# A change to a kernel

A Trainium2 kernel in raw Bass. Each change is traced through the code before it is run; then its result is given, and at the end why.

## The inputs

From the reference program:

~~~python
kernel_name = 'mk_sandwich_d1_jaxref_r8_e66c07'
~~~

The reference program's inputs, by name, type and shape:

~~~text
L0_attn_x: float32 [16, 256, 128]
L0_attn_ln_g: float32 [128]
L0_attn_ln_b: float32 [128]
L0_attn_W_h: float32 [128, 512]
L0_attn_b_h: float32 [512]
L0_attn_W_qk: float32 [128, 128]
L0_attn_b_qk: float32 [128]
L0_attn_os_gamma: float32 [4, 128]
L0_attn_os_beta: float32 [4, 128]
L0_attn_rel_emb: float32 [32, 1]
L0_attn_W_out: float32 [256, 128]
L0_attn_b_out: float32 [128]
L0_ffn_w1_w: float32 [512, 128]
L0_ffn_w1_s: float32 [512]
L0_ffn_w2_w: float32 [512, 128]
L0_ffn_w2_s: float32 [512]
L0_ffn_h1_w: float32 [512, 512]
L0_ffn_h1_s: float32 [512]
L0_ffn_h2_w: float32 [512, 512]
L0_ffn_h2_s: float32 [512]
L0_ffn_w3_w: float32 [128, 512]
L0_ffn_w3_s: float32 [128]
~~~

## The kernel

This version passes the check below. Parts that the changes do not touch are left out, as marked.

~~~python
from contextlib import ExitStack
import numpy as np
import concourse.bass as bass
from concourse import mybir
P = 128
DIM = 128
HID = 256
FFN = 512
TOKENS = 4096
ROW = 256
GROUP = 32
CHUNK = 512
CHUNKS = TOKENS // CHUNK
TILES = CHUNK // P
ROWS = CHUNK // ROW
KF = FFN // P
KH = HID // P
BUCKETS = 32
# ... lines 19 to 22 left out
W1, W2, H1, H2, W3 = 0, FFN, 2 * FFN, 2 * FFN + KF * FFN, 2 * FFN + 2 * KF * FFN
FFN_COLS = W3 + KF * DIM
FFN_PIECES = [(W1, H1), (H1, H2), (H2, FFN_COLS)]
WV, WG, WQK, WOUT = 0, HID, 2 * HID, 2 * HID + DIM
ATT_COLS = WOUT + KH * DIM
C_LNG, C_LNB, C_BG, C_BQK, C_GAMMA, C_BETA = 0, 1, 2, 4, 5, 9
C_S1, C_S2, C_SH1, C_SH2, C_S3 = 13, 17, 21, 25, 29
# ... lines 30 to 36 stand in the diff
ALU = mybir.AluOpType
ACT = mybir.ActivationFunctionType
AX_X = mybir.AxisListType.X
def build(nc, x, att_w, ffn_w, vectors, bias_v, b_out, rel_emb, one_hot, own_keys, identity, out):
    ctx = ExitStack()
    with ctx:
        def sb(name, shape, dt=F32):
            return ctx.enter_context(nc.sbuf_tensor(name, shape, dt))
        def sem(name):
            return ctx.enter_context(nc.semaphore(name))
        att = sb("att", [P, ATT_COLS])
        att_hi = sb("att_hi", [P, WOUT], F32R)
        att_lo = sb("att_lo", [P, WOUT], F32R)
        ffn = sb("ffn", [P, FFN_COLS])
        ffn_hi = sb("ffn_hi", [P, FFN_COLS], F32R)
        ffn_lo = sb("ffn_lo", [P, FFN_COLS], F32R)
        vec = sb("vec", [P, VEC_COLS])
        ident = sb("ident", [P, P])
        hot = sb("hot", [BUCKETS, GROUP * GROUP])
        own_key = sb("own_key", [P, GROUP])
        rel = sb("rel", [BUCKETS, 1])
        rel_wide = sb("rel_wide", [BUCKETS, P])
# ... lines 59 to 75 left out
        x_in = sb("x_in", [P, TILES, DIM])
        x_res = sb("x_res", [P, TILES, DIM])
        x_norm = sb("x_norm", [P, TILES, DIM])
        x_norm_b = sb("x_norm_b", [P, TILES, DIM])
        x_hat = sb("x_hat", [P, TILES, DIM])
# ... lines 81 to 93 left out
        x1 = sb("x1", [P, TILES, DIM])
        x1_hat = sb("x1_hat", [P, TILES, DIM])
        x1_res = sb("x1_res", [P, TILES, DIM])
        x1t_hi = sb("x1t_hi", [P, CHUNK], F32R)
        x1t_lo = sb("x1t_lo", [P, CHUNK], F32R)
# ... lines 99 to 102 left out
        h0_hi = sb("h0_hi", [P, KF, CHUNK], F32R)
        h0_lo = sb("h0_lo", [P, KF, CHUNK], F32R)
        gelu_t = sb("gelu_t", [P, KF, CHUNK])
        att_g = gelu_t[:, 0:2, :].rearrange("p m n -> p (m n)")[:, 0:WOUT]
        g1_hi = sb("g1_hi", [P, KF, CHUNK], F32R)
        g1_lo = sb("g1_lo", [P, KF, CHUNK], F32R)
        g2_hi, g2_lo = h0_hi, h0_lo
# ... lines 110 to 126 stand in the diff
            sem("consts_set"), sem("att_scaled"), sem("att_rounded"), sem("att_split"))
        lnb_set, bias_ps, bias_added, bias_split = sem("lnb_set"), sem("bias_ps"), sem("bias_added"), sem("bias_split")
        rel_wide_set, rel_ps, rel_set, gqk_set = sem("rel_wide_set"), sem("rel_ps"), sem("rel_set"), sem("gqk_set")
        ffn_rounded, ffn_split, lo_summed, lo_ps, lo_total_set, lo_flag_set = (
            sem("ffn_rounded"), sem("ffn_split"), sem("lo_summed"), sem("lo_ps"), sem("lo_total_set"),
            sem("lo_flag_set"))
        bn_done = {n: sem(f"bn_done_{n}") for n in bn}
        mv_done = {n: sem(f"mv_done_{n}") for n in bn}
        arg_done = {n: sem(f"arg_done_{n}") for n in bn}
        rstd_done = {n: sem(f"rstd_done_{n}") for n in bn}
        x_normed, x_hat_set, norm_b_set = sem("x_normed"), sem("x_hat_set"), sem("norm_b_set")
        xt_ps, xt_hi_set, xt_lo_set = sem("xt_ps"), sem("xt_hi_set"), sem("xt_lo_set")
        qk_ps, v_ps, gate_ps = sem("qk_ps"), sem("v_ps"), sem("gate_ps")
        qk_set, v_set, gate_set = sem("qk_set"), sem("v_set"), sem("gate_set")
        lin_k_head, quad_heads, lin_q_head = sem("lin_k_head"), sem("quad_heads"), sem("lin_q_head")
        lin_k_ps, lin_k_set, kv_ps, kv_set = sem("lin_k_ps"), sem("lin_k_set"), sem("kv_ps"), sem("kv_set")
        sim_ps, sim_biased, attn_set = sem("sim_ps"), sem("sim_biased"), sem("attn_set")
        mix_ps, gated_set = sem("mix_ps"), sem("gated_set")
        proj_ps, y_att_set, y_hat_set, x1_set, x1_hat_set = (
            sem("proj_ps"), sem("y_att_set"), sem("y_hat_set"), sem("x1_set"), sem("x1_hat_set"))
        x1_kept, x1t_ps, x1t_hi_set, x1t_lo_set = (
            sem("x1_kept"), sem("x1t_ps"), sem("x1t_hi_set"), sem("x1t_lo_set"))
        w1_ps, w2_ps, silu_set = sem("w1_ps"), sem("w2_ps"), sem("silu_set")
        h0_set, h0_hi_set, h0_lo_set = sem("h0_set"), sem("h0_hi_set"), sem("h0_lo_set")
        h1_ps, g1_hi_set, g1_lo_set = sem("h1_ps"), sem("g1_hi_set"), sem("g1_lo_set")
        h2_ps, g2_hi_set, g2_lo_set = sem("h2_ps"), sem("g2_hi_set"), sem("g2_lo_set")
        w3_ps, z_set, z_tok_ps, z_hat_set, out_ready = (
            sem("w3_ps"), sem("z_set"), sem("z_tok_ps"), sem("z_hat_set"), sem("out_ready"))
# ... lines 155 to 158 left out
        def cols(t):
            return slice(t * P, (t + 1) * P)
        def flat(buffer):
# ... lines 162 to 172 stand in the diff
            def load_residual(i):
                if follows_another(i):
                    sp.wait_ge(x1_set, i)
                sp.dma_start(x_res[:, :, :], x_chunks[i]).then_inc(res_loaded, 16)
            def store(f):
# ... lines 178 to 191 stand in the diff
                load_x(i + 2)
                store(i - 1)
            load_residual(CHUNKS - 2)
            store(CHUNKS - 3)
            load_residual(CHUNKS - 1)
            store(CHUNKS - 2)
            for f, (s, tiles, b) in HALVES:
                sp.wait_ge(out_ready, f + 1)
                sp.dma_start(out_chunks[CHUNKS - 1][:, tiles[0]:tiles[-1] + 1, :],
                             y_out[:, tiles[0]:tiles[-1] + 1, :]).then_inc(out_free, 16)
            sp.wait_ge(out_free, 16 * (CHUNKS + 2))
        @block.tensor
        def _(pe):
            def turn_x_hat(i):
                pe.wait_ge(x_hat_set, i + 1)
                for t in range(TILES):
                    last = pe.transpose(bank[B_TURN][:, cols(t)], x_hat[:, t, :], ident[:, :])
                last.then_inc(xt_ps, 1)
            def project_qk(i, after_projection=True):
                pe.wait_ge(xt_hi_set, i + 1)
                pe.wait_ge(xt_lo_set, i + 1)
                if after_projection and follows_another(i):
                    pe.wait_ge(y_att_set, i)
                ps = bank[B_TOK][:, :]
                w = slice(WQK, WQK + DIM)
                pe.matmul(ps, att_hi[:, w], xt_hi[:, :], start=True, stop=False)
                pe.matmul(ps, att_hi[:, w], xt_lo[:, :], start=False, stop=False)
                pe.matmul(ps, att_lo[:, w], xt_hi[:, :], start=False, stop=True).then_inc(qk_ps, 1)
            def project_v(i, tiles=range(TILES)):
                w = slice(WV, WV + HID)
                for t in tiles:
                    ps = bank[B_V[t // 2]][:, (t % 2) * HID:(t % 2 + 1) * HID]
                    pe.matmul(ps, xt_hi[:, cols(t)], att_hi[:, w], start=True, stop=False)
                    pe.matmul(ps, xt_lo[:, cols(t)], att_hi[:, w], start=False, stop=False)
                    pe.matmul(ps, xt_hi[:, cols(t)], att_lo[:, w], start=False, stop=False)
                    last = pe.matmul(ps, ones_r[:, :], bias_rows[:, :], start=False, stop=True)
                    if t % 2:
                        last.then_inc(v_ps, 1)
# ... lines 230 to 241 left out
            def similarities(i):
                pe.wait_ge(quad_heads, i + 1)
                pe.wait_ge(gate_set, KH * i + 1)
                for t in range(TILES):
                    last = pe.matmul(bank[B_SIM][:, cols(t)], head_t[:, QUAD_K, cols(t)],
                                     head_t[:, QUAD_Q, cols(t)], start=True, stop=True)
                last.then_inc(sim_ps, 1)
            def keys_values(i):
                pe.wait_ge(lin_k_set, i + 1)
# ... lines 251 to 257 left out
            def mix(i):
                pe.wait_ge(attn_set, i + 1)
                for k in range(KH):
# ... lines 261 to 263 left out
                    if k == 0:
                        pe.wait_ge(kv_set, i + 1)
                        pe.wait_ge(lin_q_head, i + 1)
                    for r in range(ROWS):
                        last = pe.matmul(bank[B_GATE[k]][:, r * ROW:(r + 1) * ROW],
                                         lin_kv[:, r, k * P:(k + 1) * P],
                                         head_t[:, LIN_Q, r * ROW:(r + 1) * ROW],
                                         start=False, stop=(r == ROWS - 1))
                    last.then_inc(mix_ps, 1)
            def project_out(i):
                pe.wait_ge(gated_set, KH * i + KH)
                for t in range(TILES):
                    for k in range(KH):
                        last = pe.matmul(bank[B_TOK][:, cols(t)], gated_t[:, k, cols(t)],
                                         att[:, WOUT + k * DIM:WOUT + (k + 1) * DIM],
                                         start=(k == 0), stop=(k == KH - 1))
# ... lines 280 to 287 stand in the diff
                pe.matmul(ps, ffn_hi[:, w], hi, start=start, stop=False)
# ... lines 289 to 297 stand in the diff
                        if m >= 2 and at == W2:
# ... lines 299 to 329 stand in the diff
                    pe.wait_ge(g2_hi_set, KF * f + k + 1)
                    pe.wait_ge(g2_lo_set, KF * f + k + 1)
                    last = weigh(bank[b0 + B_LAST][:, s], W3 + k * DIM, g2_hi[:, k, s], g2_lo[:, k, s],
                                 k == 0, k == KF - 1, with_lo)
                if KF - 1 in blocks:
                    last.then_inc(w3_ps, 1)
            def turn_z(f, tiles, to_bank):
                pe.wait_ge(z_set, f + 1)
                for t in tiles:
                    last = pe.transpose(bank[to_bank][:, cols(t)], z_t[:, cols(t)], ident[:, :])
                last.then_inc(z_tok_ps, 1)
# ... lines 341 to 352 stand in the diff
                      start=True, stop=True).then_inc(bias_ps, 1)
            for k in range(KH + 1):
                last = pe.matmul(bank[B_BIAS][:, HID + k:HID + k + 1], att[:, WG + k * P:WG + (k + 1) * P],
                                 col(C_LNB), start=True, stop=True)
# ... lines 357 to 377 stand in the diff
            keys_values(1)
            mix(1)
            pe.wait_ge(lo_summed, len(FFN_PIECES))
            pe.matmul(bank[0][0:1, 0:len(FFN_PIECES)], ones[:, :], lo_sums[:, :],
                      start=True, stop=True).then_inc(lo_ps, 1)
            turn_x1_hat(0)
            def steps(with_lo):
                def ffn_and_attention(i, ahead):
                    f = i - 1
                    pe.wait_ge(x1t_hi_set, f + 1)
                    pe.wait_ge(x1t_lo_set, f + 1)
                    gated_layer(f, with_lo)
                    project_out(i)
                    first_hidden_layer(f, with_lo)
# ... lines 392 to 431 stand in the diff
            has_lo = pe.value_load(lo_flag[0:1, 0:1], min_val=0, max_val=1)
            with pe.If(has_lo):
                steps(True)
# ... lines 435 to 437 left out
        def _(act):
            def activations_qk(i):
                act.wait_ge(qk_ps, i + 1)
                act.activation(qk_t[:, :], bank[B_TOK][:, :], ACT.Silu,
                               bias=bias_gqk[:, KH:KH + 1]).then_inc(qk_set, 1)
# ... lines 443 to 447 left out
            def copy_keys(i):
                act.wait_ge(lin_k_ps, i + 1)
                act.copy(flat(lin_k), bank[B_TURN][:, :]).then_inc(lin_k_set, 1)
# ... lines 451 to 455 left out
            def round_x_hat(i):
                act.wait_ge(xt_ps, i + 1)
                act.copy(xt_hi[:, :], bank[B_TURN][:, :]).then_inc(xt_hi_set, 1)
            def scale_kv(i):
                act.wait_ge(kv_ps, i + 1)
                act.mul(flat(lin_kv), bank[B_KV][:, :], 1.0 / ROW).then_inc(kv_set, 1)
            def round_ffn(p):
                a, b = FFN_PIECES[p]
                act.wait_ge(ffn_in[p], 16)
                act.copy(ffn_hi[:, a:b], ffn[:, a:b]).then_inc(ffn_rounded, 1)
            def sum_ffn_low(p):
                a, b = FFN_PIECES[p]
                act.wait_ge(ffn_split, p + 1)
                act.activation(ffn[:, a:b], ffn_lo[:, a:b].bitcast(F32), ACT.Abs,
# ... lines 470 to 476 stand in the diff
                    act.wait_ge(w1_ps, KF * f + m + 1)
                    act.activation(silu_t[:, m, s], bank[b0 + 2 * m % 4][:, s], ACT.Silu,
                                   scale=col(C_S1 + m)).then_inc(silu_set, 1)
            def gelus(f, ps_done, scale, hi, hi_set, part=WHOLE):
                s, tiles, b0 = part
                for m in range(KF):
# ... lines 483 to 485 left out
                    act.activation(hi[:, m, s], bank[b0 + m][:, s], ACT.Gelu,
                                   scale=col(scale + m)).then_inc(hi_set, 1)
            def scale_z(f, part=WHOLE):
                s, tiles, b0 = part
                act.wait_ge(w3_ps, f + 1)
                act.mul(z_t[:, s], bank[b0 + B_LAST][:, s], col(C_S3)).then_inc(z_set, 1)
            act.dma_start(rel[:, :], rel_emb).then_inc(rel_in, 16)
            act.dma_start(hot[:, :], one_hot).then_inc(rel_in, 16)
            act.dma_start(own_key[:, :], own_keys).then_inc(rel_in, 16)
# ... lines 495 to 500 left out
            act.copy(att_hi[:, :], att_g).then_inc(att_rounded, 1)
            round_x_hat(0)
            act.wait_ge(gqk_set, 1)
# ... lines 504 to 514 stand in the diff
            sum_ffn_low(0)
            copy_keys(1)
# ... lines 517 to 524 stand in the diff
                if ahead:
                    round_x_hat(i + 1)
# ... lines 527 to 543 stand in the diff
                gelus(f, h1_ps, C_SH1, g1_hi, g1_hi_set, part)
            for f, part in HALVES:
                gelus(f, h2_ps, C_SH2, g2_hi, g2_hi_set, part)
            for f, part in HALVES:
                scale_z(f, part)
        @block.vector
        def _(dve):
            def statistics(name, i, tile_of, tiles=range(TILES)):
                for t in tiles:
                    last = dve.bn_stats(bn[name][:, t, :], tile_of(t))
                last.then_inc(bn_done[name], 1)
                dve.wait_ge(bn_done[name], i + 1)
                dve.sem_inc(waits_passed, 1)
                for t in tiles:
                    last = dve.bn_aggr(mv[name][:, t, :], bn[name][:, t, :])
                last.then_inc(mv_done[name], 1)
            def normalize(name, to, tile_of, done, root=0, tiles=range(TILES)):
                for t in tiles:
                    last = dve.tensor_scalar(to[:, t, :], tile_of(t), mv[name][:, t, 0:1],
                                             rstd[name][:, root + t:root + t + 1],
                                             ALU.subtract, ALU.mult)
                last.then_inc(done, 1)
            def of(buffer):
                return lambda t: buffer[:, t, :]
# ... lines 568 to 582 stand in the diff
                                  ALU.subtract).then_inc(xt_lo_set, 1)
            def heads(i):
                dve.wait_ge(qk_set, i + 1)
                for h, done in ((LIN_K, lin_k_head), (QUAD_K, None), (QUAD_Q, quad_heads)):
                    last = dve.tensor_scalar(head_t[:, h, :], qk_t[:, :], col(C_GAMMA + h),
                                             col(C_BETA + h), ALU.mult, ALU.add)
                    if done is not None:
                        last.then_inc(done, 1)
            def attention(i):
                dve.wait_ge(sim_ps, i + 1)
                dve.scalar_tensor_tensor(sim_b[:, :, :], bank[B_SIM][:, :].rearrange("p (t q) -> p t q", q=P),
                                         1.0 / GROUP, rel_bias[:, :].unsqueeze(1).broadcast_to([P, TILES, P]),
                                         ALU.mult, ALU.add).then_inc(sim_biased, 1)
                dve.wait_ge(sim_biased, i + 1)
                dve.scalar_tensor_tensor(flat(attn), flat(sim_b), 0.0, flat(sim_b),
                                         ALU.max, ALU.mult).then_inc(attn_set, 1)
            def gate_mix(i):
                for k in range(KH):
                    dve.wait_ge(mix_ps, KH * i + k + 1)
                    dve.tensor_tensor(gated_t[:, k, :], bank[B_GATE[k]][:, :], gate_t[:, k, :],
                                      ALU.mult).then_inc(gated_set, 1)
            def add_x_norm(i):
                dve.wait_ge(proj_ps, i + 1)
                dve.wait_ge(norm_b_set, i + 1)
                dve.tensor_tensor(flat(y_att), bank[B_TOK][:, :], flat(x_norm_b),
                                  ALU.add).then_inc(y_att_set, 1)
                dve.wait_ge(y_att_set, i + 1)
                statistics("att", i, of(y_att))
            def y_normalize(i):
                dve.wait_ge(rstd_done["att"], i + 1)
                normalize("att", y_hat, of(y_att), y_hat_set)
            def add_x(i):
                dve.wait_ge(y_hat_set, i + 1)
                dve.wait_ge(res_loaded, 16 * i + 16)
                if follows_another(i):
                    dve.wait_ge(x1_kept, i)
                dve.tensor_tensor(flat(x1), flat(y_hat), flat(x_res), ALU.add).then_inc(x1_set, 1)
            def x1_statistics(i):
                dve.wait_ge(x1_set, i + 1)
                statistics("x1", i, of(x1))
            def x1_normalize(i):
                dve.wait_ge(rstd_done["x1"], i + 1)
# ... lines 625 to 631 stand in the diff
                def product(m):
                    dve.wait_ge(silu_set, KF * f + m + 1)
                    dve.wait_ge(w2_ps, KF * f + m + 1)
                    dve.scalar_tensor_tensor(h0[:, m, s], bank[b0 + 2 * m % 4 + 1][:, s], col(C_S2 + m),
                                             silu_t[:, m, s], ALU.mult, ALU.mult).then_inc(h0_set, 1)
                def low(m):
                    dve.wait_ge(h0_hi_set, KF * f + m + 1)
                    dve.tensor_tensor(h0_lo[:, m, s], h0[:, m, s], h0_hi[:, m, s].bitcast(F32),
                                      ALU.subtract).then_inc(h0_lo_set, 1)
# ... lines 641 to 645 left out
            def low_gelu(f, m, hi, lo, hi_set, lo_set, part=WHOLE):
                s, tiles, b0 = part
                dve.wait_ge(hi_set, KF * f + m + 1)
                dve.tensor_tensor(lo[:, m, s], gelu_t[:, m, s], hi[:, m, s].bitcast(F32),
                                  ALU.subtract).then_inc(lo_set, 1)
            def z_statistics(f, b=B_TOK, tiles=range(TILES)):
                dve.wait_ge(z_tok_ps, f + 1)
                statistics("ffn", f, of_bank(b), tiles)
            def z_normalize(f, b=B_TOK, tiles=range(TILES)):
                dve.wait_ge(rstd_done["ffn"], f + 1)
                normalize("ffn", z_hat, of_bank(b), z_hat_set, tiles=tiles)
# ... lines 657 to 663 left out
            x_statistics(0)
# ... lines 665 to 668 left out
            last.then_inc(lnb_set, 1)
            dve.wait_ge(rel_in, 48)
            dve.tensor_scalar(rel_wide[:, :], rel[:, 0:1].broadcast_to([BUCKETS, P]), 1.0, None,
# ... lines 672 to 677 stand in the diff
                              ALU.subtract).then_inc(att_split, 1)
            dve.wait_ge(bias_ps, 2)
            dve.wait_ge(bias_in, 32)
# ... lines 681 to 694 stand in the diff
                last = dve.tensor_tensor(rel_picked[:, n * half:(n + 1) * half, :],
                                         bank[B_REL[n]][:, :].rearrange("p (q k) -> p q k", k=GROUP),
                                         own_key[:, :].unsqueeze(1).broadcast_to([P, half, GROUP]), ALU.mult)
# ... lines 698 to 700 left out
            dve.wait_ge(rel_set, 2)
            for g in range(P // GROUP):
# ... lines 703 to 730 stand in the diff
            dve.wait_ge(lo_total_set, 1)
            dve.tensor_scalar(lo_flag[:, :], lo_total[:, :], 0.0, None, ALU.is_gt).then_inc(lo_flag_set, 1)
            def low_gelu1(f, m):
                low_gelu(f, m, g1_hi, g1_lo, g1_hi_set, g1_lo_set)
            def low_gelu2(f, m):
                low_gelu(f, m, g2_hi, g2_lo, g2_hi_set, g2_lo_set)
            def step(i, ahead):
                f = i - 1
                if ahead:
# ... lines 740 to 752 left out
                if ahead:
                    low_x_hat(i + 1)
                    x_normalize(i + 1)
                low_gelu2(f, 0)
                low_gelu2(f, 1)
                x1_normalize(i)
                low_gelu2(f, 2)
# ... lines 760 to 775 stand in the diff
                    for m in range(KF):
                        low_gelu(f, m, hi, lo, hi_set, lo_set, part)
            for f, (s, tiles, b0) in HALVES:
                z_statistics(f, b0 + B_Z, tiles)
            for f, (s, tiles, b0) in HALVES:
                z_normalize(f, b0 + B_Z, tiles)
        @block.gpsimd
        def _(pool):
# ... lines 784 to 786 left out
            def root(name, i, twice=False, tiles=range(TILES)):
                after(mv_done[name], i + 1)
                a, b = tiles[0], tiles[-1] + 1
                last = pool.tensor_scalar(arg[name][:, a:b], mv[name][:, a:b, 1], 1.0, EPS,
                                          ALU.mult, ALU.add)
                if twice:
                    last = pool.tensor_scalar(arg[name][:, TILES:2 * TILES], mv[name][:, :, 1], 1.0 + EPS,
                                              EPS * EPS, ALU.mult, ALU.add)
                    b = 2 * TILES
                last.then_inc(arg_done[name], 1)
# ... lines 797 to 802 stand in the diff
                    pool.wait_ge(y_att_set, i)
                pool.tensor_tensor(x_norm_b[:, :, :], x_norm[:, :, :],
                                   bout[:, :].unsqueeze(1).broadcast_to([P, TILES, DIM]),
                                   ALU.add).then_inc(norm_b_set, 1)
            def lin_q(i):
                after(qk_set, i + 1)
                pool.tensor_scalar(head_t[:, LIN_Q, :], qk_t[:, :], col(C_GAMMA + LIN_Q),
                                   col(C_BETA + LIN_Q), ALU.mult, ALU.add).then_inc(lin_q_head, 1)
            def round_h0(f, part=WHOLE):
                s, tiles, b0 = part
                for m in range(KF):
                    after(h0_set, KF * f + m + 1)
                    pool.tensor_scalar(h0_hi[:, m, s], h0[:, m, s], 1.0, 0.0,
                                       ALU.mult, ALU.add).then_inc(h0_hi_set, 1)
            def keep_x1(f):
                if follows_another(f):
                    pool.wait_ge(out_ready, f)
                after(x1_set, f + 1)
                pool.tensor_scalar(flat(x1_res), flat(x1), 1.0, 0.0, ALU.mult, ALU.add).then_inc(x1_kept, 1)
            def make_out(f):
                pool.wait_ge(z_hat_set, f + 1)
# ... lines 824 to 844 stand in the diff
                if ahead:
                    add_b_out(i + 1)
                    lin_q(i + 1)
                root("ffn", i - 1)
                make_out(i - 1)
                keep_x1(i)
            with pool.Fori(1, CHUNKS - 1) as i:
                step(i, True)
            step(CHUNKS - 1, False)
            for f, part in HALVES:
                round_h0(f, part)
            for f, (s, tiles, b0) in HALVES:
                root("ffn", f, tiles=tiles)
            for f, (s, tiles, b0) in HALVES:
                pool.wait_ge(z_hat_set, f + 1)
                pool.wait_ge(out_free, 16 * CHUNKS)
# ... lines 861 to 873 left out
def _one_hot():
    hot = _bucket_table()[None, :, :] == np.arange(BUCKETS)[:, None, None]
# ... lines 876 to 912 left out
~~~

## The check

Each version is built for the chip and then run in the instruction-level simulator with its race detector on. The run must end, and the outputs must be finite and agree with the reference within bounds. A version can fail by a data race, a semaphore race, a deadlock, NaN or inf, wrong values, a read of memory that it has not written, or a refusal by the build. The simulator fills memory that was never written with NaN and refuses most reads of bytes that still belong to an earlier tile. The race detector takes semaphore waits and drains, with what follows from them, as order. Queue order serves between TensorE's matmuls and transposes, except in the row-tile case below; on another engine it does not order a compute instruction's write after an earlier compute instruction's read, whatever the distance. It also counts as data races, when nothing orders them, two engines on one PSUM bank and 32-partition quadrant, reads included; two matmuls from different row tiles of one tiling mode into one bank and quadrant; and two Pool instructions in which different Q7 cores both read or both write the same 16 partitions, the cores being counted from each operand's start partition. A wait on an engine's compute instruction covers its earlier compute instructions. Most reads of SBUF or PSUM bytes last written under another tensor's name are refused, padding included.

## Change 1, to the kernel above

~~~diff
--- before.py
+++ after.py
@@ -30,7 +30,8 @@
 VEC_COLS = 30
 QUAD_Q, LIN_Q, QUAD_K, LIN_K = range(4)
 WHOLE = (slice(0, CHUNK), range(TILES), 0)
-HALVES = [(CHUNKS - 1 + h, (slice(h * ROW, (h + 1) * ROW), range(2 * h, 2 * h + 2), 4 * h)) for h in range(2)]
+HALVES = [(CHUNKS - 1 + h, (slice(h * ROW, (h + 1) * ROW), range(2 * h, 2 * h + 2), 4 - 4 * h))
+          for h in range(2)]
 F32 = mybir.dt.float32
 F32R = mybir.dt.float32r
 I32 = mybir.dt.int32
@@ -110,17 +111,19 @@
         z_t = sb("z_t", [P, CHUNK])
         z_hat = sb("z_hat", [P, TILES, DIM])
         y_out = sb("y_out", [P, TILES, DIM])
-        bn = {n: sb(f"bn_{n}", [P, TILES, 6]) for n in ("x", "att", "x1", "ffn")}
-        mv = {n: sb(f"mv_{n}", [P, TILES, 2]) for n in ("x", "att", "x1", "ffn")}
-        arg = {n: sb(f"arg_{n}", [P, 2 * TILES]) for n in ("x", "att", "x1", "ffn")}
-        rstd = {n: sb(f"rstd_{n}", [P, 2 * TILES]) for n in ("x", "att", "x1", "ffn")}
+        NORMS = ("x0", "x", "att", "x1", "ffn")
+        bn = {n: sb(f"bn_{n}", [P, TILES, 6]) for n in NORMS}
+        mv = {n: sb(f"mv_{n}", [P, TILES, 2]) for n in NORMS}
+        arg = {n: sb(f"arg_{n}", [P, 2 * TILES]) for n in NORMS}
+        rstd = {n: sb(f"rstd_{n}", [P, 2 * TILES]) for n in NORMS}
         bank = [ctx.enter_context(nc.psum_tensor(f"bank{b}", [P, CHUNK], F32)) for b in range(8)]
         B_LAST, B_V, B_TURN1, B_KV, B_GATE, B_SIM, B_TURN, B_TOK = 0, (1, 2), 3, 5, (4, 5), 4, 6, 7
         B_REL, B_BIAS = (3, 0), 2
-        B_Z = 1
+        B_LAST_Z, B_Z = 3, 1
         vec_in, att_in, x_loaded, res_loaded = sem("vec_in"), sem("att_in"), sem("x_loaded"), sem("res_loaded")
         rel_in, ident_in, bout_in, bias_in = sem("rel_in"), sem("ident_in"), sem("bout_in"), sem("bias_in")
         ffn_in = [sem(f"ffn_in{p}") for p in range(len(FFN_PIECES))]
+        out_w_in = sem("out_w_in")
         out_free = sem("out_free")
         waits_passed = sem("waits_passed")
         consts_set, att_scaled, att_rounded, att_split = (
@@ -162,11 +165,15 @@
             return buffer[:, :, :].rearrange("p t d -> p (t d)")
         def follows_another(i):
             return not (isinstance(i, int) and i == 0)
+        def x_norm_of(i):
+            return ("x", i - 1, x_in) if follows_another(i) else ("x0", 0, x_res)
+        def turn1_bank(i):
+            return B_TURN if isinstance(i, int) and i == CHUNKS - 1 else B_TURN1
         block = ctx.enter_context(nc.Block())
         @block.sync
         def _(sp):
             def load_x(i):
-                if follows_another(i):
+                if follows_another(i) and not (isinstance(i, int) and i == 1):
                     sp.wait_ge(x_hat_set, i)
                     sp.wait_ge(x_normed, i)
                 sp.dma_start(x_in[:, :, :], x_chunks[i]).then_inc(x_loaded, 16)
@@ -178,14 +185,16 @@
                 sp.wait_ge(out_ready, f + 1)
                 sp.dma_start(out_chunks[f], y_out[:, :, :]).then_inc(out_free, 16)
             sp.sem_inc(out_free, 16)
-            load_x(0)
+            load_residual(0)
             sp.dma_start(vec[:, :], vectors).then_inc(vec_in, 16)
-            sp.dma_start(att[:, :], att_w).then_inc(att_in, 16)
+            sp.dma_start(att[:, 0:WOUT], att_w[:, 0:WOUT]).then_inc(att_in, 16)
             sp.dma_start(ident[:, :], identity).then_inc(ident_in, 16)
-            load_residual(0)
-            for p, (a, b) in enumerate(FFN_PIECES):
+            load_x(1)
+            a, b = FFN_PIECES[0]
+            sp.dma_start(ffn[:, a:b], ffn_w[:, a:b]).then_inc(ffn_in[0], 16)
+            sp.dma_start(att[:, WOUT:ATT_COLS], att_w[:, WOUT:ATT_COLS]).then_inc(out_w_in, 16)
+            for p, (a, b) in list(enumerate(FFN_PIECES))[1:]:
                 sp.dma_start(ffn[:, a:b], ffn_w[:, a:b]).then_inc(ffn_in[p], 16)
-            load_x(1)
             load_x(2)
             with sp.Fori(1, CHUNKS - 2) as i:
                 load_residual(i)
@@ -280,8 +289,10 @@
                 last.then_inc(proj_ps, 1)
             def turn_x1_hat(i):
                 pe.wait_ge(x1_hat_set, i + 1)
+                if isinstance(i, int) and i == CHUNKS - 1:
+                    pe.wait_ge(lin_k_set, CHUNKS)
                 for t in range(TILES):
-                    last = pe.transpose(bank[B_TURN1][:, cols(t)], x1_hat[:, t, :], ident[:, :])
+                    last = pe.transpose(bank[turn1_bank(i)][:, cols(t)], x1_hat[:, t, :], ident[:, :])
                 last.then_inc(x1t_ps, 1)
             def weigh(ps, at, hi, lo, start, stop, with_lo):
                 w = slice(at, at + P)
@@ -289,9 +300,9 @@
                 if with_lo:
                     pe.matmul(ps, ffn_lo[:, w], hi, start=False, stop=False)
                 return pe.matmul(ps, ffn_hi[:, w], lo, start=False, stop=stop)
-            def gated_layer(f, with_lo, part=WHOLE):
+            def gated_layer(f, with_lo, part=WHOLE, blocks=range(KF)):
                 s, tiles, b0 = part
-                for m in range(KF):
+                for m in blocks:
                     for at, b, done in ((W1, 2 * m % 4, w1_ps), (W2, 2 * m % 4 + 1, w2_ps)):
                         if m >= 2 and at == W1:
                             pe.wait_ge(silu_set, KF * f + m - 1)
@@ -299,31 +310,33 @@
                             pe.wait_ge(h0_set, KF * f + m - 1)
                         weigh(bank[b0 + b][:, s], at + m * P, x1t_hi[:, s], x1t_lo[:, s], True, True,
                               with_lo).then_inc(done, 1)
-            def hidden_layer(f, at, hi, lo, hi_set, lo_set, done, with_lo, part):
+            def hidden_layer(f, at, hi, lo, hi_set, lo_set, done, blocks, with_lo, part):
                 s, tiles, b0 = part
                 def product(m, k):
                     return weigh(bank[b0 + m][:, s], at + k * FFN + m * P, hi[:, k, s], lo[:, k, s],
                                  k == 0, k == KF - 1, with_lo)
+                early = [m for m in blocks if m < KF - 1]
                 for k in range(KF - 1):
                     pe.wait_ge(hi_set, KF * f + k + 1)
                     pe.wait_ge(lo_set, KF * f + k + 1)
-                    product(0, k)
-                for k in range(KF - 1):
-                    product(1, k)
+                    product(early[0], k)
+                for m in early[1:]:
+                    for k in range(KF - 1):
+                        product(m, k)
                 pe.wait_ge(hi_set, KF * f + KF)
                 pe.wait_ge(lo_set, KF * f + KF)
-                product(0, KF - 1).then_inc(done, 1)
-                product(1, KF - 1).then_inc(done, 1)
-                for m in range(2, KF):
+                for m in early:
+                    product(m, KF - 1).then_inc(done, 1)
+                if KF - 1 in blocks:
                     for k in range(KF):
-                        last = product(m, k)
+                        last = product(KF - 1, k)
                     last.then_inc(done, 1)
-            def first_hidden_layer(f, with_lo, part=WHOLE):
-                pe.wait_ge(silu_set, KF * f + KF - 1)
+            def first_hidden_layer(f, with_lo, part=WHOLE, blocks=range(KF)):
+                pe.wait_ge(silu_set, KF * f + KF)
                 pe.wait_ge(h0_set, KF * f + KF - 1)
-                hidden_layer(f, H1, h0_hi, h0_lo, h0_hi_set, h0_lo_set, h1_ps, with_lo, part)
+                hidden_layer(f, H1, h0_hi, h0_lo, h0_hi_set, h0_lo_set, h1_ps, blocks, with_lo, part)
             def second_hidden_layer(f, with_lo, part=WHOLE):
-                hidden_layer(f, H2, g1_hi, g1_lo, g1_hi_set, g1_lo_set, h2_ps, with_lo, part)
+                hidden_layer(f, H2, g1_hi, g1_lo, g1_hi_set, g1_lo_set, h2_ps, range(KF), with_lo, part)
             def last_layer(f, blocks, with_lo, part=WHOLE):
                 s, tiles, b0 = part
                 for k in blocks:
@@ -341,12 +354,6 @@
             pe.wait_ge(consts_set, 1)
             for n in range(WARM_UP):
                 pe.matmul(bank[0][:, :], h0_hi[:, 0, 0:P], h0_hi[:, 0, :], start=True, stop=True)
-            pe.wait_ge(rel_in, 48)
-            pe.wait_ge(rel_wide_set, 1)
-            for n in range(2):
-                last = pe.matmul(bank[B_REL[n]][:, :], rel_wide[:, :], hot[:, n * CHUNK:(n + 1) * CHUNK],
-                                 start=True, stop=True)
-            last.then_inc(rel_ps, 1)
             pe.wait_ge(att_in, 16)
             pe.wait_ge(lnb_set, 1)
             pe.matmul(bank[B_BIAS][0:BR, 0:HID], lnb_pair[:, :], att[:, WV:WV + HID],
@@ -357,21 +364,30 @@
             last.then_inc(bias_ps, 1)
             pe.wait_ge(ident_in, 16)
             turn_x_hat(0)
+            pe.wait_ge(rel_in, 48)
+            pe.wait_ge(rel_wide_set, 1)
+            for n in range(2):
+                last = pe.matmul(bank[B_REL[n]][:, :], rel_wide[:, :], hot[:, n * CHUNK:(n + 1) * CHUNK],
+                                 start=True, stop=True)
+            last.then_inc(rel_ps, 1)
             pe.wait_ge(att_split, 1)
             project_qk(0)
             project_gate(0)
             pe.wait_ge(bias_split, 1)
             pe.wait_ge(gqk_set, 1)
             project_v(0)
+            turn_x_hat(1)
+            similarities(0)
+            pe.wait_ge(xt_lo_set, 2)
             turn_keys(0)
-            similarities(0)
+            pe.wait_ge(qk_set, 1)
+            project_qk(1, after_projection=False)
             keys_values(0)
-            turn_x_hat(1)
-            project_qk(1, after_projection=False)
             mix(0)
-            project_v(1)
+            pe.wait_ge(out_w_in, 16)
             pe.wait_ge(qk_set, 2)
             project_out(0)
+            project_v(1)
             turn_keys(1)
             project_gate(1)
             similarities(1)
@@ -392,40 +408,44 @@
                     if ahead:
                         turn_x_hat(i + 1)
                     second_hidden_layer(f, with_lo)
+                    if ahead:
+                        project_qk(i + 1)
                     last_layer(f, range(KF - 1), with_lo)
                     if ahead:
-                        project_qk(i + 1)
                         project_v(i + 1, range(TILES // 2))
+                    else:
+                        turn_x1_hat(i)
                     last_layer(f, [KF - 1], with_lo)
                     if ahead:
                         project_v(i + 1, range(TILES // 2, TILES))
                         pe.wait_ge(qk_set, i + 2)
-                    else:
-                        pe.wait_ge(y_att_set, i + 1)
-                    turn_z(f, range(TILES), B_TOK)
-                    if ahead:
+                        turn_z(f, range(TILES), B_TOK)
                         turn_keys(i + 1)
                         project_gate(i + 1)
-                    turn_x1_hat(i)
-                    if ahead:
                         similarities(i + 1)
                         keys_values(i + 1)
+                        turn_x1_hat(i)
                         mix(i + 1)
                 with pe.Fori(1, CHUNKS - 1) as i:
                     ffn_and_attention(i, True)
                 ffn_and_attention(CHUNKS - 1, False)
+                (fa, a), (fb, b) = HALVES
                 pe.wait_ge(x1t_hi_set, CHUNKS)
                 pe.wait_ge(x1t_lo_set, CHUNKS)
-                for f, part in HALVES:
-                    if f == CHUNKS:
-                        pe.wait_ge(z_hat_set, CHUNKS - 1)
-                    gated_layer(f, with_lo, part)
-                for f, part in HALVES:
-                    first_hidden_layer(f, with_lo, part)
-                for f, part in HALVES:
-                    second_hidden_layer(f, with_lo, part)
-                for f, part in HALVES:
-                    last_layer(f, range(KF), with_lo, part)
+                pe.wait_ge(y_att_set, CHUNKS)
+                gated_layer(fa, with_lo, a, range(KF // 2))
+                turn_z(CHUNKS - 2, range(TILES), B_LAST_Z)
+                gated_layer(fa, with_lo, a, range(KF // 2, KF))
+                pe.wait_ge(z_hat_set, CHUNKS - 1)
+                gated_layer(fb, with_lo, b, range(KF // 2))
+                first_hidden_layer(fa, with_lo, a, range(KF // 2))
+                gated_layer(fb, with_lo, b, range(KF // 2, KF))
+                first_hidden_layer(fa, with_lo, a, range(KF // 2, KF))
+                first_hidden_layer(fb, with_lo, b)
+                second_hidden_layer(fa, with_lo, a)
+                second_hidden_layer(fb, with_lo, b)
+                last_layer(fa, range(KF), with_lo, a)
+                last_layer(fb, range(KF), with_lo, b)
                 for f, (s, tiles, b0) in HALVES:
                     turn_z(f, tiles, b0 + B_Z)
             pe.wait_ge(lo_flag_set, 1)
@@ -470,7 +490,7 @@
                                accum_out=lo_sums[:, p:p + 1]).then_inc(lo_summed, 1)
             def round_x1_hat(i):
                 act.wait_ge(x1t_ps, i + 1)
-                act.copy(x1t_hi[:, :], bank[B_TURN1][:, :]).then_inc(x1t_hi_set, 1)
+                act.copy(x1t_hi[:, :], bank[turn1_bank(i)][:, :]).then_inc(x1t_hi_set, 1)
             def silu_w1(f, part=WHOLE):
                 s, tiles, b0 = part
                 for m in range(KF):
@@ -504,11 +524,13 @@
             activations_qk(0)
             activations_gate(0)
             activations_v(0)
+            round_x_hat(1)
             copy_keys(0)
             round_ffn(0)
-            round_x_hat(1)
+            act.wait_ge(lin_q_head, 1)
+            act.wait_ge(quad_heads, 1)
+            activations_qk(1)
             scale_kv(0)
-            activations_qk(1)
             round_ffn(1)
             round_ffn(2)
             activations_v(1)
@@ -517,8 +539,8 @@
             activations_gate(1)
             sum_ffn_low(1)
             scale_kv(1)
+            round_x1_hat(0)
             sum_ffn_low(2)
-            round_x1_hat(0)
             def step(i, ahead):
                 silu_w1(i - 1)
                 gelus(i - 1, h1_ps, C_SH1, g1_hi, g1_hi_set)
@@ -527,17 +549,16 @@
                 gelus(i - 1, h2_ps, C_SH2, g2_hi, g2_hi_set)
                 if ahead:
                     activations_qk(i + 1)
-                scale_z(i - 1)
-                if ahead:
+                    scale_z(i - 1)
                     activations_v(i + 1)
                     copy_keys(i + 1)
                     activations_gate(i + 1)
+                    scale_kv(i + 1)
                 round_x1_hat(i)
-                if ahead:
-                    scale_kv(i + 1)
             with act.Fori(1, CHUNKS - 1) as i:
                 step(i, True)
             step(CHUNKS - 1, False)
+            scale_z(CHUNKS - 2)
             for f, part in HALVES:
                 silu_w1(f, part)
             for f, part in HALVES:
@@ -568,15 +589,21 @@
             def of_bank(b):
                 return lambda t: bank[b][:, cols(t)]
             def x_statistics(i):
-                dve.wait_ge(x_loaded, 16 * i + 16)
-                statistics("x", i, of(x_in))
+                name, n, source = x_norm_of(i)
+                if follows_another(i):
+                    dve.wait_ge(x_loaded, 16 * i)
+                else:
+                    dve.wait_ge(res_loaded, 16)
+                statistics(name, n, of(source))
             def x_normalize_twice(i):
-                dve.wait_ge(rstd_done["x"], i + 1)
-                normalize("x", x_hat, of(x_in), x_hat_set, root=TILES)
+                name, n, source = x_norm_of(i)
+                dve.wait_ge(rstd_done[name], n + 1)
+                normalize(name, x_hat, of(source), x_hat_set, root=TILES)
             def x_normalize(i):
+                name, n, source = x_norm_of(i)
                 if follows_another(i):
                     dve.wait_ge(norm_b_set, i)
-                normalize("x", x_norm, of(x_in), x_normed)
+                normalize(name, x_norm, of(source), x_normed)
             def low_x_hat(i):
                 dve.wait_ge(xt_hi_set, i + 1)
                 dve.tensor_tensor(xt_lo[:, :], bank[B_TURN][:, :], xt_hi[:, :].bitcast(F32),
@@ -625,7 +652,7 @@
                 normalize("x1", x1_hat, of(x1), x1_hat_set)
             def low_x1_hat(i):
                 dve.wait_ge(x1t_hi_set, i + 1)
-                dve.tensor_tensor(x1t_lo[:, :], bank[B_TURN1][:, :], x1t_hi[:, :].bitcast(F32),
+                dve.tensor_tensor(x1t_lo[:, :], bank[turn1_bank(i)][:, :], x1t_hi[:, :].bitcast(F32),
                                   ALU.subtract).then_inc(x1t_lo_set, 1)
             def gated_layer(f, part=WHOLE):
                 s, tiles, b0 = part
@@ -672,6 +699,7 @@
                               ALU.mult).then_inc(rel_wide_set, 1)
             dve.wait_ge(att_in, 16)
             dve.tensor_scalar(att_g, att[:, 0:WOUT], col(C_LNG), None, ALU.mult).then_inc(att_scaled, 1)
+            x_statistics(1)
             x_normalize_twice(0)
             dve.wait_ge(att_rounded, 1)
             dve.tensor_tensor(att_lo[:, :], att_g, att_hi[:, :].bitcast(F32),
@@ -681,14 +709,15 @@
             dve.tensor_tensor(bias_gqk[:, :], bank[B_BIAS][:, HID:HID + KH + 1], col(C_BG, KH + 1), ALU.add).then_inc(gqk_set, 1)
             dve.tensor_tensor(bias_sum[:, :], bank[B_BIAS][0:BR, 0:HID], bias_raw[:, :], ALU.add).then_inc(bias_added, 1)
             low_x_hat(0)
-            x_normalize(0)
             dve.wait_ge(bias_added, 1)
             dve.tensor_copy(bias_rnd[:, :], bias_sum[:, :])
             dve.tensor_copy(bias_rows[:, :], bias_sum[:, :]).then_inc(bias_added, 1)
             dve.wait_ge(bias_added, 2)
             dve.tensor_tensor(bias_rows[GROUP:BR, :], bias_sum[GROUP:BR, :],
                               bias_rnd[GROUP:BR, :].bitcast(F32), ALU.subtract).then_inc(bias_split, 1)
+            x_normalize_twice(1)
             heads(0)
+            x_normalize(0)
             dve.wait_ge(rel_ps, 1)
             half = GROUP // 2
             for n in range(2):
@@ -703,28 +732,18 @@
                 s = slice(g * GROUP, (g + 1) * GROUP)
                 last = dve.tensor_scalar(rel_bias[s, s], rel_group[s, :], float(DIM) ** 0.5, None, ALU.mult)
             last.then_inc(rel_set, 1)
-            x_statistics(1)
-            x_normalize_twice(1)
+            low_x_hat(1)
             dve.wait_ge(rel_set, 3)
             attention(0)
-            low_x_hat(1)
-            def low_ffn(p):
-                a, b = FFN_PIECES[p]
-                dve.wait_ge(ffn_rounded, p + 1)
-                dve.tensor_tensor(ffn_lo[:, a:b], ffn[:, a:b], ffn_hi[:, a:b].bitcast(F32),
-                                  ALU.subtract).then_inc(ffn_split, 1)
-            low_ffn(0)
-            gate_mix(0)
             heads(1)
             x_normalize(1)
-            low_ffn(1)
+            gate_mix(0)
             add_x_norm(0)
             y_normalize(0)
             add_x(0)
             x1_statistics(0)
             attention(1)
             x1_normalize(0)
-            low_ffn(2)
             low_x1_hat(0)
             dve.wait_ge(lo_ps, 1)
             dve.reduce_sum(lo_total[:, :], bank[0][0:1, 0:len(FFN_PIECES)], AX_X).then_inc(lo_total_set, 1)
@@ -760,16 +779,19 @@
                 low_gelu2(f, 3)
                 if ahead:
                     heads(i + 1)
-                z_statistics(f)
+                    z_statistics(f)
+                    attention(i + 1)
                 low_x1_hat(i)
                 if ahead:
-                    attention(i + 1)
-                z_normalize(f)
+                    z_normalize(f)
             with dve.Fori(1, CHUNKS - 1) as i:
                 step(i, True)
             step(CHUNKS - 1, False)
-            for f, part in HALVES:
-                gated_layer(f, part)
+            (fa, a), (fb, b) = HALVES
+            z_statistics(CHUNKS - 2, B_LAST_Z)
+            gated_layer(fa, a)
+            z_normalize(CHUNKS - 2, B_LAST_Z)
+            gated_layer(fb, b)
             for hi, lo, hi_set, lo_set in ((g1_hi, g1_lo, g1_hi_set, g1_lo_set),
                                            (g2_hi, g2_lo, g2_hi_set, g2_lo_set)):
                 for f, part in HALVES:
@@ -797,6 +819,9 @@
                 pool.wait_ge(arg_done[name], i + 1)
                 pool.tensor_tensor(rstd[name][:, a:b], arg[name][:, a:b], minus_half[:, a:b],
                                    ALU.pow).then_inc(rstd_done[name], 1)
+            def root_x(i):
+                name, n, source = x_norm_of(i)
+                root(name, n, twice=True)
             def add_b_out(i):
                 pool.wait_ge(x_normed, i + 1)
                 if follows_another(i):
@@ -824,21 +849,29 @@
                 pool.wait_ge(out_free, 16 * f + 16)
                 pool.tensor_tensor(flat(y_out), flat(z_hat), flat(x1_res), ALU.add).then_inc(out_ready, 1)
             pool.wait_ge(consts_set, 1)
-            root("x", 0, twice=True)
+            root_x(0)
             pool.wait_ge(vec_in, 16)
             pool.wait_ge(bout_in, 16)
+            root_x(1)
+            lin_q(0)
             add_b_out(0)
-            lin_q(0)
-            root("x", 1, twice=True)
+            def low_ffn(p):
+                a, b = FFN_PIECES[p]
+                pool.wait_ge(ffn_rounded, p + 1)
+                pool.tensor_tensor(ffn_lo[:, a:b], ffn[:, a:b], ffn_hi[:, a:b].bitcast(F32),
+                                   ALU.subtract).then_inc(ffn_split, 1)
+            low_ffn(0)
+            low_ffn(1)
             pool.wait_ge(mix_ps, KH)
             lin_q(1)
             root("att", 0)
             add_b_out(1)
             root("x1", 0)
             keep_x1(0)
+            low_ffn(2)
             def step(i, ahead):
                 if ahead:
-                    root("x", i + 1, twice=True)
+                    root_x(i + 1)
                 round_h0(i - 1)
                 root("att", i)
                 root("x1", i)
~~~

### Trace

1. Hunks in order.
- `HALVES`: the first half (f=7) gets b0=4, the second (f=8) b0=0.
- `NORMS` adds an "x0" set of four small buffers; `B_LAST_Z` = bank 3; new semaphore `out_w_in`.
- `x_norm_of`, `turn1_bank`: chunk 0 statistics come from `x_res`; `x1_hat` of chunk 7 turns into bank 6.
- sync: `load_x(0)` is gone, `load_residual(0)` comes first, `att` is split into two loads, `load_x(1)` is unguarded.
- PE: `turn_x1_hat(7)` waits `lin_k_set` 8; `gated_layer` and the hidden layers take `blocks`; the rel matmuls move; the prologue, step and tail are reordered.
- ACT: `round_x_hat(1)` and `activations_qk(1)` move earlier; `round_x1_hat(0)` moves before `sum_ffn_low(2)`; `scale_z(6)` leaves the last step.
- DVE: sources follow `x_norm_of`; `low_ffn` is gone; z work of chunk 6 moves into the tail.
- Pool: `root_x`, `low_ffn` added.

2. Loads. `x_loaded` is now 16 after chunk 1, and `x_statistics(i)` waits `16 * i`: 16 for i=1, 32 for i=2, 112 for i=7. `load_x(2)` waits `x_hat_set` 2 and `x_normed` 2, the second given after all of chunk 1's reads of `x_in`. `x_res` is read by the DVE for statistics, `x_hat` and `x_norm` of chunk 0, and `load_residual(1)` waits `x1_set` 1, a later DVE increment than all three. "x" counts start at n=0 for chunk 1, so `bn_done["x"]` is 1 at its wait. These agree.

3. Split `att`. `att_g` uses columns 0:WOUT after `att_in` 16, and the bias matmuls use WV and WG columns, all below WOUT. The WOUT columns are read in `project_out(0)`, behind `pe.wait_ge(out_w_in, 16)`. Closed.

4. Prologue banks. Is bank 6 overwritten early by `turn_x_hat(1)`? `project_qk(0)` has waited `xt_hi_set` and `xt_lo_set`, so both readers are done. `turn_keys(0)` follows `pe.wait_ge(xt_lo_set, 2)`; `low_x_hat(1)` itself waited `xt_hi_set` 2. Bank 7 for `project_qk(1)` follows `qk_set` 1. `qk_t` is rewritten by `activations_qk(1)` after `lin_q_head` 1 and `quad_heads` 1, which cover LIN_K as well, since it is issued earlier on DVE. `x_hat` is rewritten by `x_normalize_twice(1)` after `low_x_hat(0)`, whose wait on `xt_hi_set` implies `xt_ps`. No race is visible; `turn_keys`' own waits are in left-out lines.

5. `low_ffn` on Pool is a `tensor_tensor` over SBUF operands only, so the rule against PSUM on GpSimd is kept. Each piece waits `ffn_rounded` p+1. Pieces 0 and 1: ACT reaches `round_ffn(1)` after `scale_kv(0)`, which needs `kv_ps` 1. PE reaches `keys_values(0)` after `project_qk(1)`. That needs nothing from Pool's `low_ffn`, since `lin_q(0)` is issued before it. No cycle there.
Piece 2 sits behind `keep_x1(0)`, which needs `x1_set` 1. DVE reaches `add_x(0)` after `gate_mix(0)`, and `root("att", 0)` serves it. So `ffn_split` can reach 3.

6. Who takes `ffn_split` 3? `sum_ffn_low(2)` on ACT, now behind `round_x1_hat(0)`:
`scale_kv(1)`, `round_x1_hat(0)`, `sum_ffn_low(2)`.
`round_x1_hat(0)` begins `act.wait_ge(x1t_ps, i + 1)`, that is `x1t_ps` >= 1. The only increment of `x1t_ps` is in `turn_x1_hat`. The unchanged PE lines after `mix(1)` are:
`pe.wait_ge(lo_summed, len(FFN_PIECES))`, the matmul to `lo_ps`, then `turn_x1_hat(0)`.
FFN_PIECES has 3 entries. `lo_summed` is incremented once per `sum_ffn_low`. After pieces 0 and 1 it is 2. PE stops at 2 < 3. ACT stops at `x1t_ps` 0 < 1, with the third increment behind it. Each waits on the other. Before the change `sum_ffn_low(2)` stood first and both counts were met.

7. Could another increment break it? The printed uses of `lo_summed` are its declaration, the accumulate instruction and the PE wait. ACT runs its stream in order, so `sum_ffn_low(2)` cannot pass the stalled wait. DVE then stops at `low_x1_hat(0)`, waiting `x1t_hi_set` 1. The stop is certain on every schedule.

8. The tail, checked in its turn. In the last step `turn_x1_hat(7)` writes bank 6 after `lin_k_set` 8; its readers `round_x1_hat(7)` and `low_x1_hat(7)` use the same bank. First half banks are 4 to 7: bank 7 is guarded by `y_att_set` 8, bank 6 by `x1t_lo_set` 8, banks 4 and 5 by `gated_set` and `kv_set`. `turn_z(6)` into bank 3 comes after the h2 gelus have been read out, since `last_layer` waited `g2_hi_set` and `g2_lo_set`. Bank conflicts are not seen.

9. But DVE order there is `z_statistics(6)`, `gated_layer(7)`, `z_normalize(6)`. `low(m)` is nested in DVE's `gated_layer` and waits `h0_hi_set` 29 to 32, given by Pool's `round_h0(7)`. The calls are in left-out lines, but `low` is nested in that function and is the only printed increment of `h0_lo_set`, which the PE needs for f=7. Pool runs `round_h0(7)` only after `step(7, False)`, which contains `make_out(6)` with `pool.wait_ge(z_hat_set, f + 1)` = 7. `z_hat_set` 7 comes from `z_normalize(6)`, behind `gated_layer(7)`. This is a second cycle, DVE against Pool. It would stop the run even if the first did not exist.

10. Weighing. The earliest stop is in the prologue: ACT on `x1t_ps` 1, PE on `lo_summed` 3. The tail cycle is never reached. No data race or semaphore race was found in the work before the stop; the gaps are the left-out waits of `turn_keys` and `keys_values`. Sizes grow by a few hundred bytes per partition only. The forecast is a hang.

Verdict before the run: it deadlocks (chance of passing: 2 in 100).

### Result

The version deadlocked.

~~~text
DeadlockException: Deadlock detected!
simulate(): machine quiescent with 23 timeline(s) still parked — deadlock:
  core 0 I-1803: parked on SemWait { wait: SyncWait { sync_type: semaphore, id: 182, ant_name: Some("x1t_ps"), wait_mode: sem_ge_imm, wait_value: Some(1), wait_reg: None }, receive_overhead_ns: 8 }
  core 0 I-2134: parked on SemWait { wait: SyncWait { sync_type: semaphore, id: 183, ant_name: Some("x1t_hi_set"), wait_mode: sem_ge_imm, wait_value: Some(1), wait_reg: None }, receive_overhead_ns: 7 }
  core 0 I-2547: parked on SemWait { wait: SyncWait { sync_type: semaphore, id: 138, ant_name: Some("mv_done_x"), wait_mode: sem_ge_reg, wait_value: None, wait_reg: Some("Pool_tmp_2544") }, receive_overhead_ns: 8 }
  core 0 I-279: parked on SemWait { wait: SyncWait { sync_type: semaphore, id: 128, ant_name: Some("lo_summed"), wait_mode: sem_ge_imm, wait_value: Some(3), wait_reg: None }, receive_overhead_ns: 29 }
[cut]
~~~

## Trying a fix

Step 6 names the fault: ACT is parked on `x1t_ps` 1 and PE on `lo_summed` 3, exactly the two parked entries; `x1t_hi_set` 1 follows from them, and the printed list is cut. Step 9 names a second cycle at `z_hat_set` 7. The third sum and `z_normalize(6)` must each come earlier.

~~~diff
--- before.py
+++ after.py
@@ -540,6 +540,6 @@
             sum_ffn_low(1)
             scale_kv(1)
+            sum_ffn_low(2)
             round_x1_hat(0)
-            sum_ffn_low(2)
             def step(i, ahead):
                 silu_w1(i - 1)
@@ -790,6 +790,6 @@
             (fa, a), (fb, b) = HALVES
             z_statistics(CHUNKS - 2, B_LAST_Z)
+            z_normalize(CHUNKS - 2, B_LAST_Z)
             gated_layer(fa, a)
-            z_normalize(CHUNKS - 2, B_LAST_Z)
             gated_layer(fb, b)
             for hi, lo, hi_set, lo_set in ((g1_hi, g1_lo, g1_hi_set, g1_lo_set),
~~~

`sum_ffn_low(2)` needs `ffn_split` 3, which Pool gives without `x1t_ps`, so PE can pass `lo_summed` 3. In the tail, `z_normalize(6)` needs only `root("ffn", 6)`; `make_out(6)` then ends and `round_h0(7)` can run. The counts stay as they were. What remains is a hazard in the reordered prologue or tail that the first stop hid, perhaps over waits in left-out lines. A pass is the likelier result. Chance of passing: 82 in 100.

The patched version passed the check.

The run confirms that both orders together pass; no run tested either order alone, and the version was not run on a chip. The patch cures the cycles, but `round_x1_hat(0)` waits behind the third sum again and DVE's `gated_layer(fa, a)` behind `z_normalize(6)`. "exactly the two parked entries": four are printed. "must each come earlier": `turn_x1_hat(0)` ahead of PE's `lo_summed` wait would also break the first.

## Why change 1 failed

The deciding rule comes from the code and the message: an engine's stream does not pass its own unmet wait. The PE lines from the `lo_summed` wait to `turn_x1_hat(0)` are the same in the passing kernel; what protected them there was ACT's order, with `sum_ffn_low(2)` first. The Trainium skill's page "Debugging Trainium Hangs" lists unsatisfiable semaphore waits as a cause of kernel hangs, so a chip would hang too (not run).

The trace in hindsight. The forecast was right, and by the real cause: step 6 decided it.

Step 3 is false in "the bias matmuls use WV and WG columns": the loop over `range(KH + 1)` has k = 2, which reads 512:640, the WQK block. That still ends at WOUT = 640, so its conclusion holds.

Step 9's tail cycle follows from the code, but the failing version stopped before it, so no run shows it. The patched version lacks it: `z_normalize(CHUNKS - 2, B_LAST_Z)` now precedes `gated_layer(fa, a)` on the DVE. The call of `low` rested on left-out lines, as step 9 said; step 4's waits in `turn_keys` are also unseen.

To carry over. When a change moves a wait ahead of an increment on one engine, find who supplies the waited value and check whether that engine first waits, directly or through other engines, for the increment now placed behind it, counting both semaphores to the exact value.
